# A change to a kernel

A Trainium2 kernel in raw Bass. Each change is traced through the code before it is run; then its result is given, and at the end why.

## The inputs

From the reference program:

~~~python
kernel_name = 'mk_dlrm_tower_d1_rec_r8_d1eba5'
~~~

The reference program's inputs, by name, type and shape:

~~~text
dense_ctx: float32 [1024, 16]
ids: int32 [1024, 39]
tbl_0: float32 [125000, 32]
tbl_1: float32 [125000, 32]
tbl_2: float32 [1250, 32]
tbl_3: float32 [1250, 32]
tbl_4: float32 [1000, 32]
tbl_5: float32 [12500, 32]
tbl_6: float32 [1000, 32]
tbl_7: float32 [1000, 32]
tbl_8: float32 [1000, 32]
tbl_9: float32 [1250, 32]
tbl_10: float32 [12500, 32]
tbl_11: float32 [125000, 32]
tbl_12: float32 [1250, 32]
tbl_13: float32 [12500, 32]
tbl_14: float32 [1250, 32]
tbl_15: float32 [1000, 32]
tbl_16: float32 [1250, 32]
tbl_17: float32 [1250, 32]
tbl_18: float32 [125000, 32]
tbl_19: float32 [125000, 32]
tbl_20: float32 [12500, 32]
tbl_21: float32 [1000, 32]
tbl_22: float32 [1000, 32]
tbl_23: float32 [1250, 32]
tbl_24: float32 [12500, 32]
tbl_25: float32 [12500, 32]
tbl_26: float32 [12500, 32]
tbl_27: float32 [1250, 32]
tbl_28: float32 [1250, 32]
tbl_29: float32 [12500, 32]
tbl_30: float32 [1250, 32]
tbl_31: float32 [125000, 32]
tbl_32: float32 [12500, 32]
tbl_33: float32 [1250, 32]
tbl_34: float32 [1250, 32]
tbl_35: float32 [12500, 32]
tbl_36: float32 [1000, 32]
tbl_37: float32 [1000, 32]
tbl_38: float32 [1250, 32]
W_top1: float32 [208, 512]
b_top1: float32 [512]
W_top2: float32 [512, 256]
b_top2: float32 [256]
W_top3: float32 [256, 1]
L0_rec_W1: float32 [1521, 128]
L0_rec_W2: float32 [2496, 128]
~~~

## The kernel

This version passes the check below.

~~~python
def build(nc, dense_ctx, ids, tables, w1a, w1b, select, ident, w1, w2, wt1, bt1, wt2, bt2, wt3, out):
    from contextlib import ExitStack
    import concourse.bass as bass
    from concourse import mybir
    FP32 = mybir.dt.float32
    BF16 = mybir.dt.bfloat16
    I32 = mybir.dt.int32
    ALU = mybir.AluOpType
    ACT = mybir.ActivationFunctionType
    BATCH, F = ids.shape
    D = tables[0].shape[1]
    NCTX = dense_ctx.shape[1]
    K1 = w1.shape[1]
    HID = K1 // 2
    FIN1 = K1 - HID
    K2 = w2.shape[1]
    M1, M2 = wt2.shape
    ROWS = select.shape[0]
    NP = w1a.shape[1]
    P = 128
    G4 = P // D
    TB = P
    NTB = BATCH // TB
    TILES = TB // G4
    BLK = 8
    QB = TILES // BLK
    HALF = 512
    TH = HALF // P
    NH = BATCH // HALF
    TPH = NTB // NH
    ILO = (F + 1) // 2
    IHI = F - ILO
    HXW = HID + F
    GHI = HID
    FILLS = [(0, 3), (3, 6), (6, 8)]
    NF = len(FILLS)
    NZ = 2 * NP
    NG = 4
    MC1, MC2 = M1 // P, M2 // P
    NM = 2 + MC1 + MC2 + 1
    Z_FREE, MAIN_FREE, A_FREE, PG_FREE = 4, NG, 2, 2 + NF
    with ExitStack() as ctx:
        def sb(name, shape, dt=FP32):
            return ctx.enter_context(nc.sbuf_tensor(name, shape, dt))
        def pb(name):
            return ctx.enter_context(nc.psum_tensor(name, [P, 512], FP32))
        def sem(name):
            return ctx.enter_context(nc.semaphore(name))
        ids_sb = sb("ids_sb", [P, NTB, F], I32)
        idx = sb("idx", [P, F], I32)
        ident_f = sb("ident_f", [P, P])
        ident_b = sb("ident_b", [P, P], BF16)
        sel = sb("sel", [ROWS, 5 * ROWS], BF16)
        w1s = sb("w1s", [ROWS, NP, HID])
        w2f = sb("w2f", [P, ILO, K2])
        w1f = sb("w1f", [HXW, ILO, FIN1])
        wt1c = sb("wt1c", [K2, M1])
        wt1f = sb("wt1f", [FIN1 + NCTX, M1])
        wt2_sb = sb("wt2_sb", [P, MC1, M2])
        wt3_sb = sb("wt3_sb", [P, MC2])
        bt1_sb = sb("bt1_sb", [P, MC1])
        bt2_sb = sb("bt2_sb", [P, MC2])
        ctx_sb = sb("ctx_sb", [P, NTB, NCTX])
        gath = sb("gath", [P, F, D])
        xT = sb("xT", [P, F, TILES])
        resid = sb("resid", [P, BLK, F])
        parts = sb("parts", [P, 2, BLK, ROWS], BF16)
        xs = sb("xs", [ROWS, 2, 2 * HALF], BF16)
        hx = sb("hx", [P, QB, BLK, HXW])
        xblk = sb("xblk", [P, QB, BLK, G4, F])
        opA = sb("opA", [ROWS, 2, 2, 2, HALF])
        z = sb("z", [ROWS, 2 + 8, HALF])
        h_sb = sb("h_sb", [P, HALF])
        pq = sb("pq", [P, ILO, HALF])
        gq = sb("gq", [HXW, ILO, HALF])
        ctxT = sb("ctxT", [FIN1 + NCTX, BATCH])
        y_sb = sb("y_sb", [1, BATCH])
        w1a_sb = pq[0:ROWS, 8, 0:NP * HID].rearrange("p (n k) -> p n k", n=NP)
        w1b_sb = pq[0:ROWS, 9, 0:NP * HID].rearrange("p (n k) -> p n k", n=NP)
        sel_f = pq[0:ROWS, 10:12, :].rearrange("p a n -> p (a n)")[:, 0:5 * ROWS]
        r1 = pq[:, 0:MC1, :]
        r2 = pq[:, MC1:MC1 + MC2, :]
        c2_sb = pq[0:K2, MC1 + MC2, :]
        f1_sb = pq[0:FIN1 + NCTX, MC1 + MC2 + 1, :]
        bank_T = pb("bank_T")
        bank_A = [pb("bank_A0"), pb("bank_A1")]
        bank_B = [pb("bank_B0"), pb("bank_B1")]
        bank_H = pb("bank_H")
        bank_G = [pb("bank_G0"), pb("bank_G1")]
        partsT_ps = bank_T[:, :].bitcast(BF16)
        s_ids = sem("s_ids")
        s_sel = sem("s_sel")
        s_ident = sem("s_ident")
        s_w1 = sem("s_w1")
        s_ctx = sem("s_ctx")
        s_wfin = sem("s_wfin")
        s_wmlp = sem("s_wmlp")
        s_gath = sem("s_gath")
        s_out = sem("s_out")
        s_const = sem("s_const")
        s_clear = sem("s_clear")
        s_xT = sem("s_xT")
        s_resid = sem("s_resid")
        s_low = sem("s_low")
        s_z = sem("s_z")
        s_idx = sem("s_idx")
        s_issue = sem("s_issue")
        s_high = sem("s_high")
        s_mid = sem("s_mid")
        s_xcopy = sem("s_xcopy")
        s_xs = sem("s_xs")
        s_opA = sem("s_opA")
        s_h = sem("s_h")
        s_hT = sem("s_hT")
        s_pgc = sem("s_pgc")
        s_ctxT = sem("s_ctxT")
        s_fc = sem("s_fc")
        s_ctxps = sem("s_ctxps")
        s_partsT = sem("s_partsT")
        s_A = sem("s_A")
        s_B = sem("s_B")
        s_main = sem("s_main")
        s_ht = sem("s_ht")
        s_pg = sem("s_pg")
        s_fin = sem("s_fin")
        block = ctx.enter_context(nc.Block())
        @block.sync
        def _(sp):
            sp.dma_start(ids_sb[:, :, :], ids.rearrange("(t p) f -> p t f", p=P)).then_inc(s_ids, 16)
            sp.dma_start(ident_f[:, :], ident).then_inc(s_ident, 16)
            sp.dma_start(sel_f[:, :], select).then_inc(s_sel, 16)
            sp.dma_start(w1a_sb[:, :, :], w1a).then_inc(s_w1, 16)
            sp.dma_start(w1b_sb[:, :, :], w1b).then_inc(s_w1, 16)
            sp.dma_start(ctx_sb[:, :, :], dense_ctx.rearrange("(t p) c -> p t c", p=P)).then_inc(s_ctx, 16)
            w2v = w2.rearrange("(i j) m -> j i m", j=HID)
            sp.wait_ge(s_clear, 1)
            sp.dma_start(w2f[0:HID, :, :], w2v[:, 0:ILO, :]).then_inc(s_wfin, 16)
            sp.dma_start(w2f[HID:P, 0:IHI, :], w2v[:, ILO:F, :]).then_inc(s_wfin, 16)
            w1v = w1.rearrange("(c i) k -> c i k", i=F)
            sp.dma_start(w1f[0:F, :, :], w1v[:, 0:ILO, HID:K1]).then_inc(s_wfin, 16)
            sp.dma_start(w1f[GHI:HXW, 0:IHI, :], w1v[:, ILO:F, HID:K1]).then_inc(s_wfin, 16)
            sp.dma_start(wt1c[:, :], wt1[FIN1:FIN1 + K2, :]).then_inc(s_wmlp, 16)
            sp.dma_start(wt1f[0:FIN1, :], wt1[0:FIN1, :]).then_inc(s_wmlp, 16)
            sp.dma_start(wt1f[FIN1:, :], wt1[FIN1 + K2:, :]).then_inc(s_wmlp, 16)
            sp.dma_start(wt2_sb[:, :, :], wt2.rearrange("(c p) m -> p c m", p=P)).then_inc(s_wmlp, 16)
            with nc.allow_non_contiguous_dma("three small vectors"):
                sp.dma_start(wt3_sb[:, :], wt3.rearrange("(c p) o -> p (c o)", p=P)).then_inc(s_wmlp, 16)
                sp.dma_start(bt1_sb[:, :], bt1.rearrange("(c p) -> p c", p=P)).then_inc(s_wmlp, 16)
                sp.dma_start(bt2_sb[:, :], bt2.rearrange("(c p) -> p c", p=P)).then_inc(s_wmlp, 16)
            sp.wait_ge(s_fc, NM * (NH + 1))
            sp.dma_start(out.rearrange("b o -> o b"), y_sb[:, :]).then_inc(s_out, 16)
            sp.wait_ge(s_out, 16)
        @block.gpsimd
        def _(pool):
            pool.wait_ge(s_ids, 16)
            with pool.Fori(0, NTB) as t:
                with pool.If(t > 0):
                    pool.wait_ge(s_xT, t)
                nc.gpsimd.tensor_copy(idx[:, :], ids_sb[:, bass.ds(t, 1), :].rearrange("p a f -> p (a f)")).then_inc(s_idx, 1)
                pool.wait_ge(s_idx, t + 1)
                pool.sem_inc(s_issue, 1)
                for f in range(F):
                    pool.indirect_dma_start(
                        out=gath[:, f, :], out_offset=None, in_=tables[f],
                        in_offset=bass.IndirectOffsetOnAxis(ap=idx[:, f:f + 1], axis=0)).then_inc(s_gath, 16)
        def x_tiles(q):
            return xT[:, :, q * BLK:(q + 1) * BLK].rearrange("p f t -> p t f")
        def part(q, n):
            return parts[:, q % 2, :, n * F:(n + 1) * F]
        @block.vector
        def _(dve):
            dve.wait_ge(s_ident, 16)
            nc.vector.tensor_copy(ident_b[:, :], ident_f[:, :])
            dve.wait_ge(s_sel, 16)
            nc.vector.tensor_copy(sel[:, :], sel_f[:, :])
            dve.wait_ge(s_w1, 32)
            nc.vector.tensor_tensor(w1s[:, :, :], w1a_sb[:, :, :], w1b_sb[:, :, :], ALU.add).then_inc(s_const, 1)
            nc.vector.memset(xblk[:, :, :, :, :], 0.0)
            nc.vector.memset(gq[0:GHI, :, :], 0.0)
            nc.vector.memset(w1f[:, :, :], 0.0)
            nc.vector.memset(gq[GHI:HXW, IHI:ILO, :], 0.0)
            nc.vector.memset(w2f[HID:P, IHI:ILO, :], 0.0)
            nc.vector.memset(pq[HID:P, IHI:ILO, :], 0.0).then_inc(s_clear, 1)
            def transpose_tile(t):
                dve.wait_ge(s_gath, (t + 1) * (16 * F))
                nc.vector.transpose(xT[:, :, :].rearrange("p f t -> p (f t)"),
                                    gath[:, :, :].rearrange("p f d -> p (f d)")).then_inc(s_xT, 1)
            def residual(k, q):
                dve.wait_ge(s_high, k + 1)
                if not (isinstance(k, int) and k == 0):
                    dve.wait_ge(s_low, k)
                nc.vector.tensor_tensor(resid[:, :, :], x_tiles(q), part(q, 0), ALU.subtract).then_inc(s_resid, 1)
            def low_part(k, q):
                dve.wait_ge(s_mid, k + 1)
                nc.vector.tensor_tensor(part(q, 2), resid[:, :, :], part(q, 1), ALU.subtract).then_inc(s_low, 1)
            def products(k, q, group):
                a = opA[:, q % 2, :, :, :]
                dve.wait_ge(s_main, NG * k + {0: 1, 1: 4, 2: 3, 3: 6}[group])
                for h in range(2):
                    if group == 0:
                        dve.wait_ge(s_opA, 4 * k + A_FREE + 3 + h)
                        nc.vector.tensor_tensor(z[:, h, :], a[:, 0, h, :], a[:, 1, h, :], ALU.mult).then_inc(s_z, 1)
                    else:
                        v = group - 1
                        dve.wait_ge(s_B, 6 * k + 2 * v + h + 1)
                        for u in range(2):
                            nc.vector.tensor_tensor(z[:, 2 + 4 * (v % 2) + 2 * h + u, :], a[:, u, h, :],
                                                    bank_B[h][0:ROWS, :], ALU.mult).then_inc(s_z, 1)
            transpose_tile(0)
            for q in range(2):
                residual(q, q)
                low_part(q, q)
            with dve.Fori(0, NTB) as t:
                for q in range(QB):
                    k = t * QB + q
                    qn = (q + 2) % QB
                    products(k, q, 0)
                    products(k, q, 1)
                    if q < 2:
                        residual(k + 2, qn)
                    elif q == 2:
                        with dve.If(t < NTB - 1):
                            transpose_tile(t + 1)
                            residual(k + 2, qn)
                    else:
                        with dve.If(t < NTB - 1):
                            residual(k + 2, qn)
                    products(k, q, 2)
                    if q < 2:
                        low_part(k + 2, qn)
                    else:
                        with dve.If(t < NTB - 1):
                            low_part(k + 2, qn)
                    products(k, q, 3)
        @block.scalar
        def _(act):
            act.sem_inc(s_opA, A_FREE)
            act.sem_inc(s_h, 1)
            act.sem_inc(s_hT, 1)
            act.sem_inc(s_pgc, PG_FREE)
            act.sem_inc(s_fc, NM)
            def copy(dst, src):
                return nc.scalar.activation(dst, src, ACT.Copy)
            def high_part(q):
                copy(part(q, 0), x_tiles(q)).then_inc(s_high, 1)
            def mid_part(k, q):
                act.wait_ge(s_resid, k + 1)
                copy(part(q, 1), resid[:, :, :]).then_inc(s_mid, 1)
            def place_x(q):
                copy(hx[:, q, :, HID:HXW], x_tiles(q))
                for g in range(G4):
                    rows = slice(g * D, (g + 1) * D)
                    last = copy(xblk[rows, q, :, g, :], x_tiles(q)[rows])
                last.then_inc(s_xcopy, 1)
            def copy_parts(k, q):
                act.wait_ge(s_partsT, k + 1)
                copy(xs[:, q % 2, :], partsT_ps[0:ROWS, :]).then_inc(s_xs, 1)
            def copy_A(k, q):
                act.wait_ge(s_z, NZ * (k - 1) + Z_FREE)
                for u in range(2):
                    for h in range(2):
                        act.wait_ge(s_A, 4 * k + 2 * u + h + 1)
                        copy(opA[:, q % 2, u, h, :], bank_A[h][0:ROWS, :]).then_inc(s_opA, 1)
            def copy_hidden(k):
                act.wait_ge(s_main, NG * (k + 1) + MAIN_FREE)
                act.wait_ge(s_ht, k + 1)
                copy(h_sb[:, :], bank_H[:, :]).then_inc(s_h, 1)
            def copy_hiddenT(k, q):
                act.wait_ge(s_ht, k + 2)
                copy(hx[:, q, :, 0:HID].rearrange("p (g t) c -> p t g c", g=2),
                     bank_T[:, :].rearrange("p (t g c) -> p t g c", t=TH, g=2)).then_inc(s_hT, 1)
            def copy_pg(k, q, i):
                for j, (t0, t1) in enumerate(FILLS):
                    act.wait_ge(s_pg, NF * (k + 1) + j + 1)
                    src = bank_G[j % 2][:, 0:(t1 - t0) * G4 * F].rearrange("p (t g f) -> p f g t", g=G4, f=F)
                    def col(dst):
                        view = dst.rearrange("p f (i g t) -> p f i g t", i=TPH, g=G4)
                        view = view[:, :, bass.ds(i, 1), :, q * BLK + t0:q * BLK + t1]
                        return view.rearrange("p f i g t -> p f (i g) t")
                    copy(col(pq[0:HID, :, :]), src[0:HID, 0:ILO])
                    copy(col(pq[HID:P, 0:IHI, :]), src[0:HID, ILO:F])
                    copy(col(gq[0:F, :, :]), src[HID:HXW, 0:ILO])
                    copy(col(gq[GHI:HXW, 0:IHI, :]), src[HID:HXW, ILO:F]).then_inc(s_pgc, 1)
            for n in range(2):
                act.wait_ge(s_ctxps, n + 1)
                copy(ctxT[FIN1:, n * 512:(n + 1) * 512], bank_G[n][0:NCTX, :]).then_inc(s_ctxT, 1)
            act.wait_ge(s_xT, 1)
            high_part(0)
            mid_part(0, 0)
            high_part(1)
            mid_part(1, 1)
            copy_parts(0, 0)
            for u in range(2):
                for h in range(2):
                    act.wait_ge(s_A, 2 * u + h + 1)
                    copy(opA[:, 0, u, h, :], bank_A[h][0:ROWS, :]).then_inc(s_opA, 1)
            act.wait_ge(s_clear, 1)
            place_x(0)
            place_x(1)
            with act.Fori(0, NH) as hb:
                with act.Fori(0, TPH) as i:
                    t = hb * TPH + i
                    for q in range(QB):
                        k = t * QB + q
                        qp, qn, q2 = (q - 1) % QB, (q + 1) % QB, (q + 2) % QB
                        def split_ahead():
                            act.wait_ge(s_partsT, k + 1)
                            high_part(q2)
                        def before():
                            copy_hidden(k - 1)
                        def ahead_x():
                            place_x(q2)
                            mid_part(k + 2, q2)
                        if q > 0:
                            copy_hidden(k - 1)
                        else:
                            with act.If(i > 0):
                                copy_hidden(k - 1)
                        if q < 2:
                            split_ahead()
                        else:
                            with act.If(t < NTB - 1):
                                if q == 2:
                                    act.wait_ge(s_xT, t + 2)
                                split_ahead()
                        if q > 0:
                            copy_hiddenT(k - 1, qp)
                        else:
                            with act.If(i > 0):
                                copy_hiddenT(k - 1, qp)
                        if q < 2:
                            ahead_x()
                        else:
                            with act.If(t < NTB - 1):
                                ahead_x()
                        if q > 0:
                            copy_pg(k - 1, qp, i)
                        else:
                            with act.If(i > 0):
                                copy_pg(k - 1, qp, nc.s_assert_within(
                                    i - 1, 0, TPH - 1, skip_runtime_bounds_check_because="the branch is taken for i > 0"))
                        if q < QB - 1:
                            copy_parts(k + 1, qn)
                            copy_A(k + 1, qn)
                        else:
                            with act.If(t < NTB - 1):
                                copy_parts(k + 1, qn)
                                copy_A(k + 1, qn)
                last = (hb + 1) * (TPH * QB) - 1
                copy_hidden(last)
                copy_hiddenT(last, QB - 1)
                copy_pg(last, QB - 1, TPH - 1)
                done = hb * NM
                def fin(n):
                    act.wait_ge(s_fin, done + n + 1)
                    return bank_G[n % 2]
                copy(c2_sb[:, :], fin(0)[0:K2, :]).then_inc(s_fc, 1)
                act.wait_ge(s_ctxT, 2)
                copy(f1_sb[FIN1:, :], ctxT[FIN1:, bass.ds(hb * HALF, HALF)])
                b1 = fin(1)
                copy(f1_sb[0:FIN1, 0:HALF // 2], b1[0:FIN1, 0:HALF // 2])
                copy(f1_sb[0:FIN1, HALF // 2:HALF], b1[64:64 + FIN1, 0:HALF // 2]).then_inc(s_fc, 1)
                act.wait_ge(s_wmlp, 16 * 7)
                for c in range(MC1):
                    nc.scalar.activation(r1[:, c, :], fin(2 + c)[:, :], ACT.Relu, bias=bt1_sb[:, c:c + 1]).then_inc(s_fc, 1)
                for c in range(MC2):
                    nc.scalar.activation(r2[:, c, :], fin(2 + MC1 + c)[:, :], ACT.Relu, bias=bt2_sb[:, c:c + 1]).then_inc(s_fc, 1)
                copy(y_sb[:, bass.ds(hb * HALF, HALF)], fin(NM - 1)[0:1, :]).then_inc(s_fc, 1)
        @block.tensor
        def _(pe):
            pe.sem_inc(s_main, MAIN_FREE)
            pe.sem_inc(s_ht, 1)
            pe.sem_inc(s_pg, NF)
            pe.sem_inc(s_z, Z_FREE)
            def matmul(dst, lhsT, rhs, first=True, last=True):
                return nc.tensor.matmul(dst, lhsT, rhs, start=first, stop=last)
            def transpose_parts(k, q):
                pe.wait_ge(s_low, k + 1)
                pe.wait_ge(s_hT, k)
                for t in range(BLK):
                    last = nc.tensor.transpose(partsT_ps[0:ROWS, t * P:(t + 1) * P], parts[:, q % 2, t, :], ident_b[:, :])
                last.then_inc(s_partsT, 1)
            def operand(n, q, h, bank, signal):
                matmul(bank[h][0:ROWS, :], sel[:, n * ROWS:(n + 1) * ROWS],
                       xs[:, q % 2, h * HALF:(h + 1) * HALF]).then_inc(signal, 1)
            def operand_A(k, q, u):
                if u == 0:
                    pe.wait_ge(s_xs, k + 1)
                for h in range(2):
                    pe.wait_ge(s_opA, 4 * k + 2 * u + h + 1)
                    operand(u, q, h, bank_A, s_A)
            def operand_B(k, q, v, h):
                pe.wait_ge(s_z, NZ * k + Z_FREE + (-2 + 2 * h if v == 0 else 4 * v + 2 * h))
                operand(2 + v, q, h, bank_B, s_B)
            def main(k, group):
                if group == 0:
                    pe.wait_ge(s_h, k + 1)
                pe.wait_ge(s_z, NZ * k + Z_FREE + 2 + 4 * group)
                room = 2 + 4 * ((group - 1) % 2)
                slots = [(0, 0, 1)] if group == 0 else [(2 * group - 1 + u, room + u, room + 2 + u) for u in range(2)]
                for prod, *zs in slots:
                    for h in range(2):
                        last = matmul(bank_H[64 * h:64 * h + HID, :], w1s[:, prod, :], z[:, zs[h], :],
                                      first=prod == 0, last=prod == NP - 1)
                last.then_inc(s_main, 1)
            def transpose_hidden(k):
                pe.wait_ge(s_h, k + 2)
                with_t = k + 1
                pe.wait_ge(s_xs, with_t + 1)
                for t in range(TH):
                    last = nc.tensor.transpose(bank_T[:, t * P:(t + 1) * P], h_sb[:, t * P:(t + 1) * P], ident_f[:, :])
                last.then_inc(s_ht, 1)
            def fill_pg(k, q, j):
                if j == 0:
                    pe.wait_ge(s_hT, k + 2)
                    pe.wait_ge(s_xcopy, k + 1)
                pe.wait_ge(s_pgc, NF * k + j - 1 + PG_FREE)
                for n, t in enumerate(range(*FILLS[j])):
                    last = matmul(bank_G[j % 2][0:HXW, n * G4 * F:(n + 1) * G4 * F], hx[:, q, t, :],
                                  xblk[:, q, t, :, :].rearrange("p g f -> p (g f)"))
                last.then_inc(s_pg, 1)
            pe.wait_ge(s_ident, 16)
            pe.wait_ge(s_ctx, 16)
            for n in range(2):
                for t in range(NTB // 2):
                    last = nc.tensor.transpose(bank_G[n][0:NCTX, t * P:(t + 1) * P], ctx_sb[:, n * NTB // 2 + t, :], ident_f[:, :])
                last.then_inc(s_ctxps, 1)
            pe.wait_ge(s_const, 1)
            pe.wait_ge(s_ctxT, 2)
            pe.wait_ge(s_low, 1)
            for t in range(BLK):
                last = nc.tensor.transpose(partsT_ps[0:ROWS, t * P:(t + 1) * P], parts[:, 0, t, :], ident_b[:, :])
            last.then_inc(s_partsT, 1)
            operand_A(0, 0, 0)
            operand_A(0, 0, 1)
            with pe.Fori(0, NH) as hb:
                with pe.Fori(0, TPH) as i:
                    t = hb * TPH + i
                    for q in range(QB):
                        k = t * QB + q
                        qp, qn = (q - 1) % QB, (q + 1) % QB
                        def earlier(step, arg=None):
                            def run():
                                if arg is None:
                                    transpose_hidden(k - 1)
                                else:
                                    fill_pg(k - 1, qp, arg)
                            if q > 0:
                                run()
                            else:
                                with pe.If(i > 0):
                                    run()
                        operand_B(k, q, 0, 0)
                        operand_B(k, q, 0, 1)
                        earlier("hidden")
                        main(k, 0)
                        operand_B(k, q, 1, 0)
                        earlier("fill", 0)
                        operand_B(k, q, 1, 1)
                        main(k, 1)
                        operand_B(k, q, 2, 0)
                        earlier("fill", 1)
                        operand_B(k, q, 2, 1)
                        if q < QB - 1:
                            transpose_parts(k + 1, qn)
                        else:
                            with pe.If(t < NTB - 1):
                                transpose_parts(k + 1, qn)
                        main(k, 2)
                        earlier("fill", 2)
                        if q < QB - 1:
                            operand_A(k + 1, qn, 0)
                            operand_A(k + 1, qn, 1)
                        else:
                            with pe.If(t < NTB - 1):
                                operand_A(k + 1, qn, 0)
                                operand_A(k + 1, qn, 1)
                        main(k, 3)
                last_k = (hb + 1) * (TPH * QB) - 1
                pe.wait_ge(s_h, last_k + 2)
                with pe.If(hb < NH - 1):
                    pe.wait_ge(s_xs, last_k + 2)
                for t in range(TH):
                    last = nc.tensor.transpose(bank_T[:, t * P:(t + 1) * P], h_sb[:, t * P:(t + 1) * P], ident_f[:, :])
                last.then_inc(s_ht, 1)
                for j in range(NF):
                    fill_pg(last_k, QB - 1, j)
                done = hb * NM
                pe.wait_ge(s_wfin, 16 * 4)
                pe.wait_ge(s_wmlp, 16 * 7)
                pe.wait_ge(s_pgc, NF * (last_k + 1) + PG_FREE)
                for f in range(ILO):
                    last = matmul(bank_G[0][:, :], w2f[:, f, :], pq[:, f, :], f == 0, f == ILO - 1)
                last.then_inc(s_fin, 1)
                for f in range(ILO):
                    for h in range(2):
                        last = matmul(bank_G[1][64 * h:64 * h + FIN1, 0:HALF // 2], w1f[:, f, :],
                                      gq[:, f, h * HALF // 2:(h + 1) * HALF // 2], f == 0, f == ILO - 1)
                last.then_inc(s_fin, 1)
                for c in range(MC1):
                    pe.wait_ge(s_fc, done + NM + max(2, 2 + c - 1))
                    cols = slice(c * P, (c + 1) * P)
                    matmul(bank_G[c % 2][:, :], wt1c[:, cols], c2_sb[:, :], True, False)
                    matmul(bank_G[c % 2][:, :], wt1f[:, cols], f1_sb[:, :], False, True).then_inc(s_fin, 1)
                for c in range(MC2):
                    pe.wait_ge(s_fc, done + NM + 2 + MC1)
                    for kc in range(MC1):
                        last = matmul(bank_G[c % 2][:, :], wt2_sb[:, kc, c * P:(c + 1) * P], r1[:, kc, :], kc == 0, kc == MC1 - 1)
                    last.then_inc(s_fin, 1)
                pe.wait_ge(s_fc, done + NM + NM - 1)
                for kc in range(MC2):
                    last = matmul(bank_G[0][0:1, :], wt3_sb[:, kc:kc + 1], r2[:, kc, :], kc == 0, kc == MC2 - 1)
                last.then_inc(s_fin, 1)
                pe.wait_ge(s_fc, done + NM + NM)
ROTATIONS = [(0, 0, 0), (19, 9, 29), (17, 0, 21), (4, 14, 28), (7, 3, 16)]
PRODUCTS = [(0, 1), (0, 2), (1, 2), (0, 3), (1, 3), (0, 4), (1, 4)]
def pair_rows(fields):
    seen, direct, swapped = set(), [], []
    for a, b in PRODUCTS:
        for ra, rb in zip(ROTATIONS[a], ROTATIONS[b]):
            distance = min((ra - rb) % fields, (rb - ra) % fields)
            new = distance not in seen
            seen.add(distance)
            for i in range(fields):
                p, q = (i + ra) % fields, (i + rb) % fields
                direct.append(p * fields + q if new else -1)
                swapped.append(q * fields + p if new and distance else -1)
    assert len(seen) == fields // 2 + 1
    return direct, swapped
def kernel(**inputs):
    import numpy as np
    import concourse.bacc as bacc
    from concourse import mybir
    from concourse.bass_utils import run_bass_kernel_spmd
    batch, fields = inputs["ids"].shape
    hidden = inputs["L0_rec_W1"].shape[1] // 2
    rows = 3 * fields
    w1 = np.asarray(inputs["L0_rec_W1"])
    padded = np.concatenate([w1[:, :hidden], np.zeros((1, hidden), w1.dtype)])
    w1a, w1b = (np.ascontiguousarray(padded[np.array(r)].reshape(len(PRODUCTS), rows, hidden).transpose(1, 0, 2))
                for r in pair_rows(fields))
    select = np.zeros((3, fields, 5, 3, fields), np.float32)
    for n, rots in enumerate(ROTATIONS):
        for r, off in enumerate(rots):
            for i in range(fields):
                select[:, (i + off) % fields, n, r, i] = 1.0
    arrays = {"dense_ctx": inputs["dense_ctx"], "ids": inputs["ids"]}
    arrays.update({f"tbl_{f}": inputs[f"tbl_{f}"] for f in range(fields)})
    arrays.update({"w1a": w1a, "w1b": w1b, "select": select.reshape(rows, 5 * rows), "ident": np.eye(128, dtype=np.float32),
                   "w1": w1, "w2": inputs["L0_rec_W2"], "wt1": inputs["W_top1"], "bt1": inputs["b_top1"],
                   "wt2": inputs["W_top2"], "bt2": inputs["b_top2"], "wt3": inputs["W_top3"]})
    nc = bacc.Bacc("TRN2", target_bir_lowering=False, num_devices=1)
    feeds, aps = {}, {}
    for name, a in arrays.items():
        a = np.ascontiguousarray(a)
        feeds[f"in_{name}"] = a
        aps[name] = nc.dram_tensor(f"in_{name}", a.shape, mybir.dt.from_np(a.dtype), kind="ExternalInput").ap()
    out = nc.dram_tensor("out_y", (batch, 1), mybir.dt.float32, kind="ExternalOutput").ap()
    build(nc, aps["dense_ctx"], aps["ids"], [aps[f"tbl_{f}"] for f in range(fields)], aps["w1a"], aps["w1b"],
          aps["select"], aps["ident"], aps["w1"], aps["w2"], aps["wt1"], aps["bt1"], aps["wt2"], aps["bt2"], aps["wt3"], out)
    result = run_bass_kernel_spmd(nc, [feeds], core_ids=[0])
    return result.results[0]["out_y"]
~~~

## The check

Each version is built for the chip and then run in the instruction-level simulator with its race detector on. The run must end, and the outputs must be finite and agree with the reference within bounds. A version can fail by a data race, a semaphore race, a deadlock, NaN or inf, wrong values, a read of memory that it has not written, or a refusal by the build. The simulator fills memory that was never written with NaN and refuses most reads of bytes that still belong to an earlier tile. The race detector takes semaphore waits and drains, with what follows from them, as order. Queue order serves between TensorE's matmuls and transposes, except in the row-tile case below; on another engine it does not order a compute instruction's write after an earlier compute instruction's read, whatever the distance. It also counts as data races, when nothing orders them, two engines on one PSUM bank and 32-partition quadrant, reads included; two matmuls from different row tiles of one tiling mode into one bank and quadrant; and two Pool instructions in which different Q7 cores both read or both write the same 16 partitions, the cores being counted from each operand's start partition. A wait on an engine's compute instruction covers its earlier compute instructions. Most reads of SBUF or PSUM bytes last written under another tensor's name are refused, padding included.

## Change 1, to the kernel above

~~~diff
--- before.py
+++ after.py
@@ -35,10 +35,15 @@
     FILLS = [(0, 3), (3, 6), (6, 8)]
     NF = len(FILLS)
     NZ = 2 * NP
+    BY_B0, BY_B1, SELF, BY_B2 = range(4)
     NG = 4
+    Z_OF = [0, 4, 8, 10]
+    ROOM = [0, 4, 0, 8]
+    ROOM_AFTER = [-1, -2, 1, 0]
+    WEIGHTS = [(1, 2), (3, 4), (0,), (5, 6)]
     MC1, MC2 = M1 // P, M2 // P
     NM = 2 + MC1 + MC2 + 1
-    Z_FREE, MAIN_FREE, A_FREE, PG_FREE = 4, NG, 2, 2 + NF
+    Z_FREE, MAIN_FREE, A_FREE, PG_FREE = 4, NG, 2, 2 + 2 * NF
     with ExitStack() as ctx:
         def sb(name, shape, dt=FP32):
             return ctx.enter_context(nc.sbuf_tensor(name, shape, dt))
@@ -69,12 +74,13 @@
         hx = sb("hx", [P, QB, BLK, HXW])
         xblk = sb("xblk", [P, QB, BLK, G4, F])
         opA = sb("opA", [ROWS, 2, 2, 2, HALF])
-        z = sb("z", [ROWS, 2 + 8, HALF])
+        z = sb("z", [ROWS, 3 * 4, HALF])
         h_sb = sb("h_sb", [P, HALF])
         pq = sb("pq", [P, ILO, HALF])
         gq = sb("gq", [HXW, ILO, HALF])
-        ctxT = sb("ctxT", [FIN1 + NCTX, BATCH])
-        y_sb = sb("y_sb", [1, BATCH])
+        rows_sb = sb("rows_sb", [FIN1 + NCTX, BATCH])
+        ctxT = rows_sb[FIN1:, :]
+        y_sb = rows_sb[0:1, :]
         w1a_sb = pq[0:ROWS, 8, 0:NP * HID].rearrange("p (n k) -> p n k", n=NP)
         w1b_sb = pq[0:ROWS, 9, 0:NP * HID].rearrange("p (n k) -> p n k", n=NP)
         sel_f = pq[0:ROWS, 10:12, :].rearrange("p a n -> p (a n)")[:, 0:5 * ROWS]
@@ -195,17 +201,18 @@
                 nc.vector.tensor_tensor(part(q, 2), resid[:, :, :], part(q, 1), ALU.subtract).then_inc(s_low, 1)
             def products(k, q, group):
                 a = opA[:, q % 2, :, :, :]
-                dve.wait_ge(s_main, NG * k + {0: 1, 1: 4, 2: 3, 3: 6}[group])
+                dve.wait_ge(s_main, NG * k + ROOM_AFTER[group] + MAIN_FREE)
                 for h in range(2):
-                    if group == 0:
-                        dve.wait_ge(s_opA, 4 * k + A_FREE + 3 + h)
-                        nc.vector.tensor_tensor(z[:, h, :], a[:, 0, h, :], a[:, 1, h, :], ALU.mult).then_inc(s_z, 1)
-                    else:
-                        v = group - 1
-                        dve.wait_ge(s_B, 6 * k + 2 * v + h + 1)
-                        for u in range(2):
-                            nc.vector.tensor_tensor(z[:, 2 + 4 * (v % 2) + 2 * h + u, :], a[:, u, h, :],
-                                                    bank_B[h][0:ROWS, :], ALU.mult).then_inc(s_z, 1)
+                    if group == SELF:
+                        nc.vector.tensor_tensor(z[:, ROOM[group] + h, :], a[:, 0, h, :], a[:, 1, h, :], ALU.mult).then_inc(s_z, 1)
+                        continue
+                    v = (BY_B0, BY_B1, BY_B2).index(group)
+                    dve.wait_ge(s_B, 6 * k + 2 * v + h + 1)
+                    for u in range(2):
+                        if v == 0:
+                            dve.wait_ge(s_opA, 4 * k + A_FREE + 2 * u + h + 1)
+                        nc.vector.tensor_tensor(z[:, ROOM[group] + 2 * h + u, :], a[:, u, h, :],
+                                                bank_B[h][0:ROWS, :], ALU.mult).then_inc(s_z, 1)
             transpose_tile(0)
             for q in range(2):
                 residual(q, q)
@@ -213,25 +220,25 @@
             with dve.Fori(0, NTB) as t:
                 for q in range(QB):
                     k = t * QB + q
-                    qn = (q + 2) % QB
-                    products(k, q, 0)
-                    products(k, q, 1)
+                    q2 = (q + 2) % QB
+                    products(k, q, BY_B0)
+                    if q == 2:
+                        with dve.If(t < NTB - 1):
+                            dve.wait_ge(s_xcopy, k + 2)
+                            transpose_tile(t + 1)
+                    products(k, q, BY_B1)
+                    products(k, q, SELF)
                     if q < 2:
-                        residual(k + 2, qn)
-                    elif q == 2:
-                        with dve.If(t < NTB - 1):
-                            transpose_tile(t + 1)
-                            residual(k + 2, qn)
+                        residual(k + 2, q2)
                     else:
                         with dve.If(t < NTB - 1):
-                            residual(k + 2, qn)
-                    products(k, q, 2)
+                            residual(k + 2, q2)
+                    products(k, q, BY_B2)
                     if q < 2:
-                        low_part(k + 2, qn)
+                        low_part(k + 2, q2)
                     else:
                         with dve.If(t < NTB - 1):
-                            low_part(k + 2, qn)
-                    products(k, q, 3)
+                            low_part(k + 2, q2)
         @block.scalar
         def _(act):
             act.sem_inc(s_opA, A_FREE)
@@ -255,12 +262,10 @@
             def copy_parts(k, q):
                 act.wait_ge(s_partsT, k + 1)
                 copy(xs[:, q % 2, :], partsT_ps[0:ROWS, :]).then_inc(s_xs, 1)
-            def copy_A(k, q):
-                act.wait_ge(s_z, NZ * (k - 1) + Z_FREE)
-                for u in range(2):
-                    for h in range(2):
-                        act.wait_ge(s_A, 4 * k + 2 * u + h + 1)
-                        copy(opA[:, q % 2, u, h, :], bank_A[h][0:ROWS, :]).then_inc(s_opA, 1)
+            def copy_A(k, q, u):
+                for h in range(2):
+                    act.wait_ge(s_A, 4 * k + 2 * u + h + 1)
+                    copy(opA[:, q % 2, u, h, :], bank_A[h][0:ROWS, :]).then_inc(s_opA, 1)
             def copy_hidden(k):
                 act.wait_ge(s_main, NG * (k + 1) + MAIN_FREE)
                 act.wait_ge(s_ht, k + 1)
@@ -269,53 +274,67 @@
                 act.wait_ge(s_ht, k + 2)
                 copy(hx[:, q, :, 0:HID].rearrange("p (g t) c -> p t g c", g=2),
                      bank_T[:, :].rearrange("p (t g c) -> p t g c", t=TH, g=2)).then_inc(s_hT, 1)
-            def copy_pg(k, q, i):
-                for j, (t0, t1) in enumerate(FILLS):
-                    act.wait_ge(s_pg, NF * (k + 1) + j + 1)
-                    src = bank_G[j % 2][:, 0:(t1 - t0) * G4 * F].rearrange("p (t g f) -> p f g t", g=G4, f=F)
-                    def col(dst):
-                        view = dst.rearrange("p f (i g t) -> p f i g t", i=TPH, g=G4)
-                        view = view[:, :, bass.ds(i, 1), :, q * BLK + t0:q * BLK + t1]
-                        return view.rearrange("p f i g t -> p f (i g) t")
-                    copy(col(pq[0:HID, :, :]), src[0:HID, 0:ILO])
-                    copy(col(pq[HID:P, 0:IHI, :]), src[0:HID, ILO:F])
-                    copy(col(gq[0:F, :, :]), src[HID:HXW, 0:ILO])
-                    copy(col(gq[GHI:HXW, 0:IHI, :]), src[HID:HXW, ILO:F]).then_inc(s_pgc, 1)
+            def copy_pg(k, q, i, j):
+                t0, t1 = FILLS[j]
+                act.wait_ge(s_pg, NF * (k + 2) + j + 1)
+                src = bank_G[(NF * q + j) % 2][:, 0:(t1 - t0) * G4 * F].rearrange("p (t g f) -> p f g t", g=G4, f=F)
+                def col(dst):
+                    view = dst.rearrange("p f (i g t) -> p f i g t", i=TPH, g=G4)
+                    view = view[:, :, bass.ds(i, 1), :, q * BLK + t0:q * BLK + t1]
+                    return view.rearrange("p f i g t -> p f (i g) t")
+                copy(col(pq[0:HID, :, :]), src[0:HID, 0:ILO])
+                copy(col(pq[HID:P, 0:IHI, :]), src[0:HID, ILO:F])
+                copy(col(gq[0:F, :, :]), src[HID:HXW, 0:ILO])
+                copy(col(gq[GHI:HXW, 0:IHI, :]), src[HID:HXW, ILO:F]).then_inc(s_pgc, 1)
             for n in range(2):
                 act.wait_ge(s_ctxps, n + 1)
-                copy(ctxT[FIN1:, n * 512:(n + 1) * 512], bank_G[n][0:NCTX, :]).then_inc(s_ctxT, 1)
+                copy(ctxT[:, n * 512:(n + 1) * 512], bank_G[n][0:NCTX, :]).then_inc(s_ctxT, 1)
             act.wait_ge(s_xT, 1)
             high_part(0)
             mid_part(0, 0)
+            copy_parts(0, 0)
             high_part(1)
             mid_part(1, 1)
-            copy_parts(0, 0)
-            for u in range(2):
-                for h in range(2):
-                    act.wait_ge(s_A, 2 * u + h + 1)
-                    copy(opA[:, 0, u, h, :], bank_A[h][0:ROWS, :]).then_inc(s_opA, 1)
+            copy_A(0, 0, 0)
+            copy_A(0, 0, 1)
             act.wait_ge(s_clear, 1)
             place_x(0)
             place_x(1)
             with act.Fori(0, NH) as hb:
                 with act.Fori(0, TPH) as i:
                     t = hb * TPH + i
+                    before = nc.s_assert_within(i - 1, 0, TPH - 1, skip_runtime_bounds_check_because="used where i > 0")
                     for q in range(QB):
                         k = t * QB + q
-                        qp, qn, q2 = (q - 1) % QB, (q + 1) % QB, (q + 2) % QB
+                        q_1, qn, q2 = (q - 1) % QB, (q + 1) % QB, (q + 2) % QB
+                        def finish_before():
+                            copy_hidden(k - 1)
+                            if q == 0 or q >= 2:
+                                copy_pg(k - 2, q2, i if q >= 2 else before, 1)
+                            else:
+                                with act.If(i > 0):
+                                    copy_pg(k - 2, q2, before, 1)
+                            copy_hiddenT(k - 1, q_1)
+                            if q == 0 or q >= 2:
+                                copy_pg(k - 2, q2, i if q >= 2 else before, 2)
+                            else:
+                                with act.If(i > 0):
+                                    copy_pg(k - 2, q2, before, 2)
                         def split_ahead():
                             act.wait_ge(s_partsT, k + 1)
                             high_part(q2)
-                        def before():
-                            copy_hidden(k - 1)
-                        def ahead_x():
-                            place_x(q2)
-                            mid_part(k + 2, q2)
+                        def copy_operands(ahead):
+                            if ahead:
+                                place_x(q2)
+                            copy_A(k + 1, qn, 0)
+                            if ahead:
+                                mid_part(k + 2, q2)
+                            copy_A(k + 1, qn, 1)
                         if q > 0:
-                            copy_hidden(k - 1)
+                            finish_before()
                         else:
                             with act.If(i > 0):
-                                copy_hidden(k - 1)
+                                finish_before()
                         if q < 2:
                             split_ahead()
                         else:
@@ -324,39 +343,39 @@
                                     act.wait_ge(s_xT, t + 2)
                                 split_ahead()
                         if q > 0:
-                            copy_hiddenT(k - 1, qp)
+                            copy_pg(k - 1, q_1, i, 0)
                         else:
                             with act.If(i > 0):
-                                copy_hiddenT(k - 1, qp)
+                                copy_pg(k - 1, q_1, before, 0)
                         if q < 2:
-                            ahead_x()
-                        else:
+                            copy_parts(k + 1, qn)
+                            copy_operands(True)
+                        elif q == 2:
+                            copy_parts(k + 1, qn)
                             with act.If(t < NTB - 1):
-                                ahead_x()
-                        if q > 0:
-                            copy_pg(k - 1, qp, i)
-                        else:
-                            with act.If(i > 0):
-                                copy_pg(k - 1, qp, nc.s_assert_within(
-                                    i - 1, 0, TPH - 1, skip_runtime_bounds_check_because="the branch is taken for i > 0"))
-                        if q < QB - 1:
-                            copy_parts(k + 1, qn)
-                            copy_A(k + 1, qn)
+                                place_x(q2)
+                            copy_A(k + 1, qn, 0)
+                            with act.If(t < NTB - 1):
+                                mid_part(k + 2, q2)
+                            copy_A(k + 1, qn, 1)
                         else:
                             with act.If(t < NTB - 1):
                                 copy_parts(k + 1, qn)
-                                copy_A(k + 1, qn)
+                                copy_operands(True)
                 last = (hb + 1) * (TPH * QB) - 1
                 copy_hidden(last)
+                copy_pg(last - 1, QB - 2, TPH - 1, 1)
                 copy_hiddenT(last, QB - 1)
-                copy_pg(last, QB - 1, TPH - 1)
+                copy_pg(last - 1, QB - 2, TPH - 1, 2)
+                for j in range(NF):
+                    copy_pg(last, QB - 1, TPH - 1, j)
                 done = hb * NM
                 def fin(n):
                     act.wait_ge(s_fin, done + n + 1)
                     return bank_G[n % 2]
                 copy(c2_sb[:, :], fin(0)[0:K2, :]).then_inc(s_fc, 1)
                 act.wait_ge(s_ctxT, 2)
-                copy(f1_sb[FIN1:, :], ctxT[FIN1:, bass.ds(hb * HALF, HALF)])
+                copy(f1_sb[FIN1:, :], ctxT[:, bass.ds(hb * HALF, HALF)])
                 b1 = fin(1)
                 copy(f1_sb[0:FIN1, 0:HALF // 2], b1[0:FIN1, 0:HALF // 2])
                 copy(f1_sb[0:FIN1, HALF // 2:HALF], b1[64:64 + FIN1, 0:HALF // 2]).then_inc(s_fc, 1)
@@ -370,7 +389,7 @@
         def _(pe):
             pe.sem_inc(s_main, MAIN_FREE)
             pe.sem_inc(s_ht, 1)
-            pe.sem_inc(s_pg, NF)
+            pe.sem_inc(s_pg, 2 * NF)
             pe.sem_inc(s_z, Z_FREE)
             def matmul(dst, lhsT, rhs, first=True, last=True):
                 return nc.tensor.matmul(dst, lhsT, rhs, start=first, stop=last)
@@ -389,19 +408,20 @@
                 for h in range(2):
                     pe.wait_ge(s_opA, 4 * k + 2 * u + h + 1)
                     operand(u, q, h, bank_A, s_A)
-            def operand_B(k, q, v, h):
-                pe.wait_ge(s_z, NZ * k + Z_FREE + (-2 + 2 * h if v == 0 else 4 * v + 2 * h))
-                operand(2 + v, q, h, bank_B, s_B)
+            def operand_B(k, q, v):
+                for h in range(2):
+                    pe.wait_ge(s_z, NZ * k + Z_FREE + (-2, 2, 6)[v] + 2 * h)
+                    operand(2 + v, q, h, bank_B, s_B)
             def main(k, group):
-                if group == 0:
+                if group == BY_B0:
                     pe.wait_ge(s_h, k + 1)
-                pe.wait_ge(s_z, NZ * k + Z_FREE + 2 + 4 * group)
-                room = 2 + 4 * ((group - 1) % 2)
-                slots = [(0, 0, 1)] if group == 0 else [(2 * group - 1 + u, room + u, room + 2 + u) for u in range(2)]
-                for prod, *zs in slots:
+                count = 2 * len(WEIGHTS[group])
+                pe.wait_ge(s_z, NZ * k + Z_FREE + Z_OF[group] + count)
+                for u, prod in enumerate(WEIGHTS[group]):
                     for h in range(2):
-                        last = matmul(bank_H[64 * h:64 * h + HID, :], w1s[:, prod, :], z[:, zs[h], :],
-                                      first=prod == 0, last=prod == NP - 1)
+                        slot = ROOM[group] + len(WEIGHTS[group]) * h + u
+                        last = matmul(bank_H[64 * h:64 * h + HID, :], w1s[:, prod, :], z[:, slot, :],
+                                      first=group == BY_B0 and u == 0, last=group == BY_B2 and u == 1)
                 last.then_inc(s_main, 1)
             def transpose_hidden(k):
                 pe.wait_ge(s_h, k + 2)
@@ -416,7 +436,7 @@
                     pe.wait_ge(s_xcopy, k + 1)
                 pe.wait_ge(s_pgc, NF * k + j - 1 + PG_FREE)
                 for n, t in enumerate(range(*FILLS[j])):
-                    last = matmul(bank_G[j % 2][0:HXW, n * G4 * F:(n + 1) * G4 * F], hx[:, q, t, :],
+                    last = matmul(bank_G[(NF * q + j) % 2][0:HXW, n * G4 * F:(n + 1) * G4 * F], hx[:, q, t, :],
                                   xblk[:, q, t, :, :].rearrange("p g f -> p (g f)"))
                 last.then_inc(s_pg, 1)
             pe.wait_ge(s_ident, 16)
@@ -433,50 +453,59 @@
             last.then_inc(s_partsT, 1)
             operand_A(0, 0, 0)
             operand_A(0, 0, 1)
+            operand_B(0, 0, 0)
             with pe.Fori(0, NH) as hb:
                 with pe.Fori(0, TPH) as i:
                     t = hb * TPH + i
                     for q in range(QB):
                         k = t * QB + q
-                        qp, qn = (q - 1) % QB, (q + 1) % QB
-                        def earlier(step, arg=None):
-                            def run():
-                                if arg is None:
-                                    transpose_hidden(k - 1)
-                                else:
-                                    fill_pg(k - 1, qp, arg)
-                            if q > 0:
-                                run()
+                        q_1, qn, q2 = (q - 1) % QB, (q + 1) % QB, (q + 2) % QB
+                        def finish_before():
+                            operand_B(k, q, 0)
+                            main(k - 1, BY_B2)
+                            if q == 0 or q >= 2:
+                                fill_pg(k - 2, q2, 1)
+                                fill_pg(k - 2, q2, 2)
                             else:
                                 with pe.If(i > 0):
-                                    run()
-                        operand_B(k, q, 0, 0)
-                        operand_B(k, q, 0, 1)
-                        earlier("hidden")
-                        main(k, 0)
-                        operand_B(k, q, 1, 0)
-                        earlier("fill", 0)
-                        operand_B(k, q, 1, 1)
-                        main(k, 1)
-                        operand_B(k, q, 2, 0)
-                        earlier("fill", 1)
-                        operand_B(k, q, 2, 1)
+                                    fill_pg(k - 2, q2, 1)
+                                    fill_pg(k - 2, q2, 2)
+                            transpose_hidden(k - 1)
+                        if q > 0:
+                            finish_before()
+                        else:
+                            with pe.If(i > 0):
+                                finish_before()
+                        operand_B(k, q, 1)
+                        main(k, BY_B0)
+                        if q > 0:
+                            fill_pg(k - 1, q_1, 0)
+                        else:
+                            with pe.If(i > 0):
+                                fill_pg(k - 1, q_1, 0)
                         if q < QB - 1:
                             transpose_parts(k + 1, qn)
                         else:
                             with pe.If(t < NTB - 1):
                                 transpose_parts(k + 1, qn)
-                        main(k, 2)
-                        earlier("fill", 2)
+                        operand_B(k, q, 2)
+                        main(k, BY_B1)
                         if q < QB - 1:
                             operand_A(k + 1, qn, 0)
+                            main(k, SELF)
                             operand_A(k + 1, qn, 1)
                         else:
                             with pe.If(t < NTB - 1):
                                 operand_A(k + 1, qn, 0)
+                            main(k, SELF)
+                            with pe.If(t < NTB - 1):
                                 operand_A(k + 1, qn, 1)
-                        main(k, 3)
                 last_k = (hb + 1) * (TPH * QB) - 1
+                with pe.If(hb < NH - 1):
+                    operand_B(last_k + 1, 0, 0)
+                main(last_k, BY_B2)
+                fill_pg(last_k - 1, QB - 2, 1)
+                fill_pg(last_k - 1, QB - 2, 2)
                 pe.wait_ge(s_h, last_k + 2)
                 with pe.If(hb < NH - 1):
                     pe.wait_ge(s_xs, last_k + 2)
~~~

### Trace

1. Hunks in order.
 - Constants: group names, Z_OF, ROOM, ROOM_AFTER, WEIGHTS; PG_FREE becomes 2 + 2*NF = 8.
 - `z` goes from 10 to 12 slots; `ctxT` and `y_sb` become views of `rows_sb`.
 - DVE: order B0, B1, SELF, B2; `transpose_tile` moves earlier behind an `s_xcopy` wait.
 - ACT: `copy_A` loses its `s_z` wait; `copy_pg` handles one fill per call, spread over two blocks; start-up and tail are reordered.
 - PE: `s_pg` starts at 6; `operand_B(k,0)` and `main(k-1,BY_B2)` move to the next step; fills lag; bank_G parity follows `NF * q + j`.

2. Space. `z` gains 2*512*4 = 4096 bytes per partition, while `rows_sb` replaces two 4096-byte rows by one. The net is zero. `y_sb` is partition 0 and `ctxT` starts at FIN1, so the bytes are disjoint. Each is written under `rows_sb` before its read: `s_ctxT` precedes the f1 copy, and `s_fc` precedes the output DMA.

3. Does every z slot have a free reader before its rewrite? `main` runs B0, B1, SELF, B2, so `s_main` after them is 4k+5, 4k+6, 4k+7, 4k+8.
 - B0 (slots 0-3) waits for 4k+3, which is `main(k-1,SELF)`, the last reader of 0-1; B0's own reader is earlier.
 - B1 (4-7) waits for 4k+2, which is `main(k-1,BY_B1)`.
 - SELF (0-1) waits for 4k+5, which is `main(k,BY_B0)`.
 - B2 (8-11) waits for 4k+4, which is `main(k-1,BY_B2)`.
 At k=0 the initial four satisfy B0's 3 and B1's 2. All rewrites are ordered.

4. Does `main` read the right products? DVE raises `s_z` 4, 4, 2, 4 times; Z_OF + count gives 4, 8, 10, 14, all plus Z_FREE. The slot `ROOM + len*h + u` equals the written `ROOM + 2*h + u`, and `ROOM + h` for SELF. WEIGHTS (1,2), (3,4), (0,), (5,6) agree with PRODUCTS, where 0 is (0,1). `first` is set only at B0, u=0, once per h. The PSUM page of the Trainium skill says that `first_mm` clears the bank's `has_written` bits over the quadrants written; the halves start at 0 and 64, so neither start clears the other's bits. `main(k-1,BY_B2)` is issued before `main(k,BY_B0)`, which also waits for `s_h` k+1, meaning `copy_hidden(k-1)` has read bank_H.

5. bank_B. `operand_B` adds (-2, 2, 6)[v] + 2h. For v=1, h=0 that is NZ*k+Z_FREE+2: both B0 products of h=0 are done. For v=2, h=0 it is +6: B1's h=0 pair. For v=0 it is -2, the previous block's 12, which is B2's h=0 pair. `s_B` order stays v-major. No read meets a write in the bank.

6. Is opA overwritten early now that `NZ * (k - 1) + Z_FREE` is gone? `copy_A(k+1,..)` writes the half read by products(k-1). It waits for `s_A` from `operand_A(k+1,..)`, which PE issues after `operand_B(k,2)`. That waited for `s_z` of at least NZ*k+Z_FREE+6, so all fourteen products of k-1 are complete. The removed wait is implied. New reads wait for `s_opA` 4k+2+2u+h+1, in copy order; SELF, after both B groups, inherits the last count.

7. xT. At q=2, k=4t+2, `transpose_tile(t+1)` overwrites tile t. `place_x` of block m leaves `s_xcopy` at m+1; tile t's last block is k+1, hence k+2 is exact, and the preceding `high_part` on ACT is covered too. DVE's own earlier residual read of block k+1 is not ordered by the queue; however `low_part(k+1)` in the previous step waits for `s_mid` k+2, and that `mid_part` waited for `s_resid`. That chain closes it. ACT waits for `s_xT` t+2 before the next tile's `high_part`.

8. bank_G and the counters. Fill n = 3k+j uses bank n%2, since 3*4t is even. It waits for n-1+8, meaning n-1 copies finished, so copy n-2 of the same bank is done. `copy_pg` waits for 3(k+2)+j+1 = 6+n+1, the fill itself. ACT order at step k is (k-2,1), (k-2,2), (k-1,0); PE issues the same sequence. First trips: k=1 copies only (0,0); k=2 copies (0,1), (0,2), (1,0). The half's tail runs (last-1,1), (last-1,2), (last,0..2). At the next half q=0 and q=1 skip under `i > 0`. No count is lost or doubled.

9. hx and xblk. `place_x(q2)` at step k replaces block k-2, whose fills were last read by fill 2. `copy_pg(k-2,..,2)` earlier in that ACT step waited for it; at a new half the tail did. Ordered.

10. bank_T and xs. `transpose_hidden(k-1)` waits for `s_xs` k+1; `transpose_parts(k+1)` waits for `s_hT` k+1, which is `copy_hiddenT(k-1)`. `copy_parts(k+1)` overwrites xs last read by `operand_B(k-1,2)`, earlier in PE's queue than the transpose it waits for. The moved start-up `copy_parts(0)` needs `s_low` 1, available after `mid_part(0,0)`; PE's next transpose follows `s_xs` 1. Closed.

11. Parts. `high_part(q2)` waits for `s_partsT` k+1; that transpose waited for `s_low` k+1, so DVE reads of the old halves are over. `residual(k+2)` waits for `s_low` k+2.

12. Can a cycle form? In step k: PE issues B0 operands, `main(k-1,BY_B2)` and lagging fills, then waits for `s_h`; ACT's `copy_hidden(k-1)` needs only that main. `copy_hiddenT` then releases fill (k-1,0). ACT's `copy_A(k+1,0)` needs B1 products only; `mid_part(k+2)` needs residual after SELF, which needs `main(k,BY_B0)`. `operand_A(k+1,1)` needs `copy_A(k+1,0)`, ahead of mid. B2 needs the previous block's main. At q=2 the `s_xcopy` block was placed before `copy_A(k,..)`, which B0 already needed. In the half's tail, `operand_B(last_k+1,0,0)` waits on B2 products of last_k, needing only earlier mains. No cycle.

13. Builder. `before` is evaluated outside its branch, but its runtime check is skipped as in the old form and it is used only for i > 0. Intermediate constants such as -1 are followed by +4.

14. Forecast: the riskiest access is the early overwrite of xT, closed by `dve.wait_ge(s_xcopy, k + 2)` together with the `s_mid` wait. Nothing remains open, so a pass is expected.

Verdict before the run: it passes the check (chance of passing: 88 in 100).

### Result

The version passed the check.

## Why change 1 passed

A near version failed with a data race:

~~~text
PsumBankConflict: PSUM bank conflict (core 0): PE WRITE(bank_G0) and the earlier Activation READ(bank_G0) both use PSUM bank 6, partitions 0-31, and nothing orders them: the earlier instruction is Activation instruction #59 and engine PE is only synchronized with Activation instructions through #57.
Prior Instruction I-898 : ACT Activation out=[dt.float32@pq_set:R[Activation_tmp_896][[10240, 64], [512, 19], [32, 4], [1, 2]]] in=[dt.float32@bank_G0_set+20:[[512, 64], [1, 19], [39, 4], [156, 2]], 0, 1, 0] func=ActivationFunctionType.Copy 
[cut]
~~~

From that version to this one:

~~~diff
--- before.py
+++ after.py
@@ -278,5 +278,5 @@
                 t0, t1 = FILLS[j]
                 act.wait_ge(s_pg, NF * (k + 2) + j + 1)
-                src = bank_G[j % 2][:, 0:(t1 - t0) * G4 * F].rearrange("p (t g f) -> p f g t", g=G4, f=F)
+                src = bank_G[(NF * q + j) % 2][:, 0:(t1 - t0) * G4 * F].rearrange("p (t g f) -> p f g t", g=G4, f=F)
                 def col(dst):
                     view = dst.rearrange("p f (i g t) -> p f i g t", i=TPH, g=G4)
@@ -437,5 +437,5 @@
                 pe.wait_ge(s_pgc, NF * k + j - 1 + PG_FREE)
                 for n, t in enumerate(range(*FILLS[j])):
-                    last = matmul(bank_G[j % 2][0:HXW, n * G4 * F:(n + 1) * G4 * F], hx[:, q, t, :],
+                    last = matmul(bank_G[(NF * q + j) % 2][0:HXW, n * G4 * F:(n + 1) * G4 * F], hx[:, q, t, :],
                                   xblk[:, q, t, :, :].rearrange("p g f -> p (g f)"))
                 last.then_inc(s_pg, 1)
~~~

The easiest place to break is bank_G once a block's fills trail into later steps. With n = 3k + j, `pe.wait_ge(s_pgc, NF * k + j - 1 + PG_FREE)` guarantees copies 0 to n-2 only. That suffices only if the previous user of the bank is fill n-2 or an earlier one, which `bank_G[(NF * q + j) % 2]` ensures: QB is 4, so 3q + j and n have one parity.

The near version used `j % 2`, so fill (k,2) and fill (k+1,0) both took bank_G0 while the later one, fill n, awaited bank copies only up to n-2. Its message shows a bank_G0 read whose last count is 2 at step 156, which is the two-tile fill `(6, 8)`. Offset 20 and count 19 mark `src[0:HID, ILO:F]`, the second copy of that call. PE's order stopped at #57, likely `copy_hiddenT`, which ACT issues just before `copy_pg(k - 2, q2, ..., 2)`; the write is likely the next block's fill 0, which waits on `s_hT`.

In the starting kernel `j % 2` was safe because `copy_hiddenT(k)` came after all of `copy_pg(k-1, ...)`, so that `s_hT` wait covered fill 2. The rule, two engines on one bank and quadrant, is in the check, the message and the PSUM page.

The trace in hindsight. The forecast was right. Step 8 decided it: n-1 copies finished means copy n-2 is done, and bank n%2 makes that the right one. It recounts correctly, though step 14 named xT rather than bank_G as the riskiest access. One line of step 1 is false: `operand_B(k, q, 0)` does not move to the next step; it stays at the head of step k, or goes before the step at the start of a half, and only `main(k - 1, BY_B2)` moves to the next step. No later step rests on that line, and none of the others proved false. Step 13 rested partly on a guess about the builder, that `before` may be evaluated outside its branch at i = 0; the pass settles that for the build and the simulator. The pass agrees with steps 7 and 12, on the xT overwrite and the absence of a cycle; nothing was run on a chip.

To carry over. When work on alternating PSUM banks is deferred so that another wait no longer covers it, number the fills across blocks and check that the bank's previous user is one the remaining counted wait includes.
